# A change to a kernel

A Trainium2 kernel in raw Bass. Each change is traced through the code before it is run; then its result is given, and at the end why.

## The inputs

From the reference program:

~~~python
kernel_name = 'mk_adj_preln_d2_adj_r2_3fe8db'
~~~

The reference program's inputs, by name, type and shape:

~~~text
x: float32 [4096, 128]
adj: float32 [4096, 4096]
L0_gnn_W_msg: float32 [128, 128]
L0_gnn_b_msg: float32 [128]
L0_gnn_W_ih: float32 [384, 128]
L0_gnn_W_hh: float32 [384, 128]
L0_gnn_b_ih: float32 [384]
L0_gnn_b_hh: float32 [384]
L1_gnn_beta: float32 [1]
~~~

## The kernel

This version passes the check below. Parts that the changes do not touch are left out, as marked.

~~~python
import concourse.bass as bass
from concourse import mybir
from contextlib import ExitStack
def gnn_gru_then_masked_attention(
    nc: bass.Bass,
    x: bass.AP,
    adj: bass.AP,
    W_msg: bass.AP,
    b_msg: bass.AP,
    W_ih: bass.AP,
    W_hh: bass.AP,
    b_ih: bass.AP,
    b_hh: bass.AP,
    beta: bass.AP,
    out: bass.AP,
):
    f32, f16, i32 = mybir.dt.float32, mybir.dt.float16, mybir.dt.int32
    ALU = mybir.AluOpType
    ACT = mybir.ActivationFunctionType
    AX = mybir.AxisListType
    N, D = x.shape
    P = 128
    QD = 32
    G = 16
    NT = N // P
    R = 4
    CH = R * P
    NC = N // CH
    PIECE = 512
    NP = N // PIECE
    KB = PIECE // P
    NK = N // P
    SLOTS = 4
    NPAIR = NK // 2
    NGRP = 4
    NWHOLE, NTURN, NSPLIT = 2, 2, 4
    AHEAD = 3
    NB = 4
    W = 2 * D + 1
    LN_EPS = 1e-5
    NEG = 1e9
    H_SCALE = 2.0 ** 8
    A_SCALE = 2.0 ** 10
    Q_SCALE = 2.0 ** 8
    L_SCALE = Q_SCALE * Q_SCALE
    P_LOG_SCALE = 6.931471805599453
    adj_v = adj.rearrange("(c r p) k -> p c r k", p=P, r=R)
    adj_q = adj.rearrange("(c g r) (b a m) -> c b a r g m", r=QD, g=G, a=4, m=P)
    x_v = x.rearrange("(b p j) d -> p b (j d)", p=P, j=R)
    out_v = out.rearrange("(b p j) d -> p b j d", p=P, j=R)
    def tile_cols(ap, j):
        return ap.rearrange("p (i j) -> p j i", j=R)[:, j, :]
    ctx = ExitStack()
    with ctx:
        def sb(name, shape, dt):
            return ctx.enter_context(nc.sbuf_tensor(name, shape, dt))
        def sem(name):
            return ctx.enter_context(nc.semaphore(name))
        ring = sb("adj_ring", [P, SLOTS, R, PIECE], f32)
        xs = sb("xs", [P, NT, D], f32)
# ... lines 61 to 67 left out
        q_hi = sb("q_hi", [P, N], f16)
        q_lo = sb("q_lo", [P, N], f16)
        k_hi = sb("k_hi", [P, N], f16)
        k_lo = sb("k_lo", [P, N], f16)
        vals = sb("vals", [P, NT, W + 1], f16)
        w_nat = sb("w_nat", [P, 7, D], f32)
        wT = sb("wT", [P, 7, D], f32)
        ident = sb("ident", [P, P], f32)
# ... lines 76 to 82 left out
        p_bias = sb("p_bias", [P, 1], f32)
# ... lines 84 to 91 left out
        m_row = sb("m_row", [P, NT], f32)
        h_st = sb("h_st", [P, R, D], f32)
        hT = sb("hT", [P, CH], f32)
        aggT = sb("aggT", [P, CH], f32)
        msgT = sb("msgT", [P, CH], f32)
        rT = sb("rT", [P, CH], f32)
        zT = sb("zT", [P, CH], f32)
        tT = sb("tT", [P, CH], f32)
        nT = sb("nT", [P, CH], f32)
        dT = sb("dT", [P, CH], f32)
        x1_st = sb("x1_st", [P, R, D], f32)
        z1 = sb("z1", [P, R, D], f32)
        h1s = sb("h1s", [P, R, D], f32)
        h1n = sb("h1n", [P, R, D], f32)
        neg_mean = sb("neg_mean", [P, NT], f32)
        h_scale = sb("h_scale", [P, R], f32)
        mxo = sb("mxo", [P, NC * G], f32)
        sq = sb("sq", [P, R, D], f32)
        n2 = sb("n2", [P, R], f32)
        va2 = sb("va2", [P, 2 * R], f32)
        rs2 = sb("rs2", [P, 2 * R], f32)
        c1 = sb("c1", [P, 2 * R], f32)
        c2 = sb("c2", [P, 2 * R], f32)
        p_hi = sb("p_hi", [P, NB, CH], f16)
        p_lo = sb("p_lo", [P, NB, CH], f16)
        m_quad = sb("m_quad", [P, NC, G], f32)
        m_now = sb("m_now", [P, G], f32)
        minus_one = sb("minus_one", [P, 1], f32)
        idle = sb("idle", [P, NP + 1], f32)
        sums = sb("sums", [P, R, W], f32)
        o_den = sb("o_den", [P, R], f32)
        o_t, o_st = x1_st, h_st
        masks = h0[:, :, :].rearrange("p (s r q) d -> p s r (q d)", s=2, r=R)
        ring_q = [ring[:, s, :, :].rearrange("p r n -> p (r n)").rearrange("p (g m) -> p g m", g=G)
                  for s in range(SLOTS)]
        turned_mask = turned[:, :, :, :].rearrange("p a b n -> p (a b) n")
        ps = ctx.enter_context(nc.psum_tensor("ps", [P, 8, 512], f32))
        tile2 = [ps[:, 2 * b:2 * b + 2, :].rearrange("p a n -> p (a n)") for b in range(2)]
        AGG, G5, G6, G7 = (ps[:, b, :] for b in (4, 5, 6, 7))
        accs = [ps[:, 4 + r, :] for r in range(R)]
        s_x = [sem(f"x_loaded{g}") for g in range(2)]
        s_w = sem("weights_loaded")
        s_b = sem("biases_loaded")
        s_ring = [sem(f"ring_loaded{s}") for s in range(SLOTS)]
        s_ring1 = [sem(f"ring_loaded_again{s}") for s in range(SLOTS)]
        s_ident0 = sem("ident_zeroed")
        s_ident = sem("ident_ready")
# ... lines 139 to 183 left out
        s_vh = sem("vals_hi_ready")
        s_qkl = sem("qk_lo_ready")
        s_vl = sem("vals_lo_ready")
        s_m = sem("row_max_ready")
        s_ma = sem("mask_taken")
        s_mk = sem("mask_ready")
        s_mq = sem("odd_mask_ready")
        s_tm = sem("mask_tile_turned")
        s_am = sem("mask_added")
        s_s = sem("logits_ready")
        s_p = sem("probs_ready")
        s_pl = sem("probs_lo_ready")
        s_pv = sem("probs_used")
        s_accd = sem("acc_evacuated_by_dve")
        s_acca = sem("acc_evacuated_by_act")
        s_den = sem("denominators_inverted")
        s_o = sem("output_staged")
        s_out = sem("out_stored")
        def even(p):
            return p % 4 < 2
        def n_of(p):
            return p // 4 * 2 + p % 2
        ODD = [p for p in range(NPAIR) if not even(p)]
        GATE = 14
        def nth(c, p):
            return NPAIR // 2 * c + n_of(p)
        def tile_of(n):
            return n // 8 * 2 + n % 2, n % 8 // 2, n % 2 == 1
        block = ctx.enter_context(nc.Block())
        @block.sync
        def _(sp):
            def load(c, pc, waits, layer):
                for semaphore, value in waits:
                    sp.wait_ge(semaphore, value)
                slot = pc % SLOTS
                if pc % 2:
                    for a in range(4):
                        sp.dma_start(ring_q[slot][QD * a:QD * (a + 1), :, :],
                                     adj_q[c, pc, a, :, :, :]).then_inc((s_ring1 if layer else s_ring)[slot], 16)
                else:
                    sp.dma_start(ring[:, slot, :, :], adj_v[:, c, :, pc * PIECE:(pc + 1) * PIECE])\
                      .then_inc((s_ring1 if layer else s_ring)[slot], 16)
            def free0(c, pc):
                return [(s_mxd, NP * c + pc + 1)]
            def free1(c, pc):
                return [(s_tm if pc % 2 else s_ma, NK // 2 * c + KB * (pc // 2 + 1))]
            def before(c, pc, free):
                return free(c - 1, pc + NP - SLOTS) if pc < SLOTS else free(c, pc - SLOTS)
            for pc in range(NP):
                load(0, pc, before(0, pc, free0) if pc >= SLOTS else [], 0)
            with sp.Fori(1, NC) as c:
                for pc in range(NP):
                    load(c, pc, before(c, pc, free0), 0)
            for pc in range(NP):
                load(0, pc, before(0, pc, free1) if pc >= SLOTS else free0(NC - 1, pc + NP - SLOTS), 1)
            def store(c):
                sp.wait_ge(s_o, c + 1)
                sp.dma_start(out_v[:, c, :, :], o_st[:, :, :]).then_inc(s_out, 16)
            with sp.Fori(1, NC) as c:
                for pc in range(NP):
                    if pc == 6:
                        store(c - 1)
                    load(c, pc, before(c, pc, free1), 1)
            store(NC - 1)
            sp.wait_ge(s_out, 16 * NC)
        @block.gpsimd
        def _(pool):
            seq = [0]
            def link(ins):
                seq[0] += 1
                ins.then_inc(pool_seq, 1)
                pool.wait_ge(pool_seq, seq[0])
            nc.gpsimd.memset(ident[:, :], 0.0).then_inc(s_ident0, 1)
            pool.wait_ge(s_ident0, 1)
            nc.gpsimd.affine_select(out=ident[:, :], in_=ident[:, :], compare_op=ALU.not_equal, fill=1.0,
                                    base=0, pattern=[[-1, P]], channel_multiplier=1).then_inc(s_ident, 1)
            nc.gpsimd.memset(minus_one[:, :], -1.0)
            nc.gpsimd.memset(vals[:, :, 2 * D:2 * D + 1], H_SCALE).then_inc(s_ones, 1)
            def lo(c, p):
                n = nth(c, p)
                b = n_of(p) % NSPLIT
                pool.wait_ge(s_hi, n + 1)
                nc.gpsimd.tensor_tensor(split_lo[:, b, :], turned[:, n_of(p) % NTURN, :, :].rearrange("p j n -> p (j n)"),
                                        split_hi[:, b, :], ALU.subtract).then_inc(s_lo, 1)
            def scale_h0(m):
                pool.wait_ge(s_z0, m + 1)
                pool.wait_ge(s_rs0, min(m, 1) + 1)
                s8 = slice(8 * m, 8 * m + 8)
                nc.gpsimd.tensor_tensor(h0[:, s8, :], h0[:, s8, :], rs[:, s8].unsqueeze(2).broadcast_to([P, 8, D]),
                                        ALU.mult).then_inc(s_h0, 1)
            def stage_h(g):
                pool.wait_ge(s_h0, NGRP)
                nc.gpsimd.tensor_copy(h_st[:, :, :], h0[:, bass.ds(g * R, R), :]).then_inc(s_hst, 1)
            def gate(g, base):
                pool.wait_ge(s_nT, g + 1)
                nc.gpsimd.tensor_tensor(dT[:, :], hT[:, :], nT[:, :], ALU.subtract).then_inc(pool_seq, 1)
                pool.wait_ge(pool_seq, base + 1)
                nc.gpsimd.tensor_tensor(dT[:, :], dT[:, :], zT[:, :], ALU.mult).then_inc(pool_seq, 1)
                pool.wait_ge(pool_seq, base + 2)
                nc.gpsimd.tensor_tensor(dT[:, :], dT[:, :], nT[:, :], ALU.add).then_inc(s_g, 1)
            def h1(g):
                pool.wait_ge(s_rs, g + 1)
                nc.gpsimd.tensor_tensor(h1s[:, :, :], z1[:, :, :], h_scale[:, :].unsqueeze(2).broadcast_to([P, R, D]),
                                        ALU.mult).then_inc(s_h1, 1)
            def vals_lo(g):
                pool.wait_ge(s_vh, g + 1)
                nc.gpsimd.tensor_tensor(vals[:, bass.ds(g * R, R), 0:D], h1s[:, :, :],
                                        vals[:, bass.ds(g * R, R), D:2 * D], ALU.subtract).then_inc(s_vl, 1)
            scale_h0(0)
            for p in ODD:
                lo(0, p)
                if p == 3:
                    for m in range(1, NGRP):
                        scale_h0(m)
            stage_h(0)
            def chunk0(c, older):
                for p in ODD:
                    if p == GATE:
                        gate(c - 1, 2 * (c - 1))
                    lo(c, p)
                    if older and p == 7:
                        h1(c - 2)
                    if older and p == 11:
                        vals_lo(c - 2)
                stage_h(c)
# ... lines 309 to 311 left out
            def hold(i):
                nc.gpsimd.tensor_tensor(idle[:, i:i + 1], ident[:, 0:1], ident[:, 0:1], ALU.mult)
            def mask(c, pc):
                slot = pc % SLOTS
                if pc == 1:
                    pool.wait_ge(s_m, c + 1)
                pool.wait_ge(s_ring1[slot], 64 * (2 * c + 1 + pc // SLOTS))
                hold(pc)
                nc.gpsimd.tensor_scalar(ring[:, slot, :, :], ring[:, slot, :, :], -1.0, NEG * L_SCALE,
                                        ALU.add, ALU.mult).then_inc(pool_mask, 1)
                pool.wait_ge(pool_mask, NP // 2 * c + pc // 2 + 1)
                nc.gpsimd.tensor_tensor(ring_q[slot], ring_q[slot], m_now[:, :].unsqueeze(2)
                                        .broadcast_to([P, G, P]), ALU.subtract).then_inc(s_mq, 1)
            def output(c, first):
                pool.wait_ge(s_den, c + 1)
                nc.gpsimd.tensor_tensor(o_t[:, :, :], sums[:, :, 0:D], sums[:, :, D:2 * D], ALU.add).then_inc(pool_out, 1)
                pool.wait_ge(pool_out, 2 * c + 1)
                nc.gpsimd.tensor_tensor(o_t[:, :, :], o_t[:, :, :], o_den[:, :].unsqueeze(2).broadcast_to([P, R, D]),
                                        ALU.mult).then_inc(pool_out, 1)
                pool.wait_ge(pool_out, 2 * c + 2)
                if not first:
                    pool.wait_ge(s_out, 16 * c)
                hold(NP)
                nc.gpsimd.tensor_tensor(o_st[:, :, :], o_t[:, :, :], xs[:, bass.ds(c * R, R), :], ALU.add).then_inc(s_o, 1)
            h1(NC - 2)
            vals_lo(NC - 2)
# ... lines 338 to 342 left out
            def chunk1(c, first):
                for pc in (1, 3, 5, 7):
                    if pc == 5:
                        output(c - 1, first)
                    mask(c, pc)
# ... lines 348 to 352 left out
        def _(act):
# ... lines 354 to 370 left out
            def h_z(m):
                act.wait_ge(s_st, min(m, 1) + 1)
                for t in range(8 * m, 8 * m + 8):
                    last = nc.scalar.activation(h0[:, t, :], xs[:, t, :], ACT.Relu, bias=neg_mean[:, t:t + 1])
                last.then_inc(s_z0, 1)
            def h_hi(m):
                act.wait_ge(s_h0, m + 1)
                nc.scalar.activation(h0_hi[:, 4 * m:4 * m + 4, :], h0[:, 8 * m + 4:8 * m + 8, :], ACT.Copy,
                                     scale=H_SCALE).then_inc(s_h0hi, 1)
# ... lines 380 to 397 left out
            def take_agg(g):
                act.wait_ge(s_agg, NPAIR * (g + 1))
                nc.scalar.activation(aggT[:, :], AGG, ACT.Copy, scale=1.0 / (H_SCALE * A_SCALE)).then_inc(s_aggT, 1)
            def take_qk(g):
                act.wait_ge(s_qps, g + 1)
                nc.scalar.activation(q_hi[:, bass.ds(g * CH, CH)], G6, ACT.Copy, scale=Q_SCALE)
                nc.scalar.activation(k_hi[:, bass.ds(g * CH, CH)], G6, ACT.Copy,
                                     scale=k_scale[:, :]).then_inc(s_qk, 1)
# ... lines 406 to 418 left out
            def late(g, p):
                if p == 2:
                    act.wait_ge(s_z1, g + 1)
                    for r in range(R):
                        last = nc.scalar.activation(sq[:, r, :], z1[:, r, :], ACT.Square, accum_out=n2[:, r:r + 1])
                    last.then_inc(s_n2, 1)
                if p == 7:
                    take_qk(g)
                if p == 9:
                    act.wait_ge(s_h1, g + 1)
                    nc.scalar.activation(vals[:, bass.ds(g * R, R), D:2 * D], h1s[:, :, :], ACT.Copy).then_inc(s_vh, 1)
# ... lines 430 to 443 left out
            def chunk0(c, older, final):
                for p in range(2, NPAIR):
                    evacuate(c, p)
                    gru(c - 1, p)
                    if older:
                        late(c - 2, p)
                if not final:
                    evacuate(c + 1, 0)
                    evacuate(c + 1, 1)
                take_agg(c)
# ... lines 454 to 457 left out
            def less_one(c, m, r):
                pc = 2 * m
                if r == 0:
                    act.wait_ge(s_ring1[pc % SLOTS], 16 * (2 * c + 1 + pc // SLOTS))
                nc.scalar.activation(masks[:, m % 2, r, :], ring[:, pc % SLOTS, r, :], ACT.Identity,
                                     bias=minus_one[:, :]).then_inc(s_ma, 1)
            for p in range(2, NPAIR):
                gru(NC - 1, p)
# ... lines 466 to 471 left out
            def probs(c, n):
                U = NK * c + n
                if tile_of(n)[2]:
                    act.wait_ge(s_am, NK // 2 * c + n // 2 + 1)
                else:
                    act.wait_ge(s_s, U + 1)
                if not (isinstance(c, int) and U < NB):
                    act.wait_ge(s_pv, U - NB + 1)
                nc.scalar.activation(p_hi[:, n % NB, :], ps[:, n % NB, :], ACT.Exp,
                                     bias=p_bias[:, :], scale=1.0 / L_SCALE)
                nc.scalar.activation(ps[:, n % NB, :], ps[:, n % NB, :], ACT.Exp,
                                     bias=p_bias[:, :], scale=1.0 / L_SCALE).then_inc(s_p, 1)
            def take_sums(c, first):
                act.wait_ge(s_pv, NK * (c + 1))
                if not first:
                    act.wait_ge(s_o, c)
                for r in (2, 3):
                    nc.scalar.activation(sums[:, r, :], accs[r][:, 0:W], ACT.Copy).then_inc(s_acca, 1)
            def chunk1(c, age, final):
                for n in range(NK):
                    if age and n == 2:
                        take_sums(c - 1, age == 1)
                    probs(c, n)
                    r, m = (n + 1) % 8, (n + 1) // 8 + 1
                    if r < R and (m < NGRP or not final) and not (n < 7 and age == 0):
                        less_one(*((c, m) if m < NGRP else (c + 1, m - NGRP)), r)
            chunk1(0, 0, False)
            chunk1(1, 1, False)
            with act.Fori(2, NC - 1) as c:
                chunk1(c, 2, False)
            chunk1(NC - 1, 2, True)
            take_sums(NC - 1, False)
        @block.vector
        def _(dve):
            seq = [0]
            def link(ins):
                seq[0] += 1
                ins.then_inc(dve_seq, 1)
                dve.wait_ge(dve_seq, seq[0])
            def rsqrt(y, a, t, h, chain):
                chain(nc.vector.tensor_scalar(y.bitcast(i32), a.bitcast(i32), -0.5, float(0x5F3759DF), ALU.mult, ALU.add))
                chain(nc.vector.tensor_scalar(h, a, -0.5, None, ALU.mult))
                for _ in range(3):
                    chain(nc.vector.tensor_tensor(t, y, y, ALU.mult))
                    chain(nc.vector.tensor_tensor(t, t, h, ALU.mult))
                    chain(nc.vector.scalar_tensor_tensor(out=y, in0=t, scalar=1.5, in1=y, op0=ALU.add, op1=ALU.mult))
            def statistics(t0, t1):
                dve.wait_ge(s_x[1] if t0 else s_x[0], 16)
                for t in range(t0, t1):
                    last = nc.vector.bn_stats(stats[:, t, :], xs[:, t, :])
                link(last)
# ... lines 523 to 525 left out
                s8 = slice(t0, t1)
                nc.vector.tensor_scalar(neg_mean[:, s8], mv[:, s8, 0], -1.0, None, ALU.mult).then_inc(s_st, 1)
                link(nc.vector.tensor_scalar(va[:, s8], mv[:, s8, 1], LN_EPS, None, ALU.add))
                rsqrt(rs[:, s8], va[:, s8], nt1[:, s8], nt2[:, s8], link)
                nc.vector.tensor_scalar(rs[:, s8], rs[:, s8], 1.0, None, ALU.mult).then_inc(s_rs0, 1)
            def h_lo(m):
                dve.wait_ge(s_h0hi, m + 1)
                nc.vector.scalar_tensor_tensor(out=h0_lo[:, 4 * m:4 * m + 4, :], in0=h0[:, 8 * m + 4:8 * m + 8, :],
                                               scalar=H_SCALE, in1=h0_hi[:, 4 * m:4 * m + 4, :],
                                               op0=ALU.mult, op1=ALU.subtract).then_inc(s_h0lo, 1)
            def turn(c, p):
                n, pc, j0 = nth(c, p), p // 2, 2 * (p % 2)
                if p % 2 == 0:
                    dve.wait_ge(s_ring[pc % SLOTS], 64 * (2 * c + 1 + pc // SLOTS))
                if p >= 6 or not (isinstance(c, int) and c == 0):
                    dve.wait_ge(s_lo, n - NTURN + 1)
                nc.vector.transpose(turned[:, n_of(p) % NTURN, :, :],
                                    ring_q[pc % SLOTS].rearrange("p g (c j) -> p j g c", c=QD)
                                    [:, j0:j0 + 2, :, :]).then_inc(s_tn, 1)
            def row_max(c, pc):
                if pc % 2 == 0:
                    dve.wait_ge(s_t, nth(c, 2 * pc + 1) + 1)
                    nc.vector.tensor_reduce(mx[:, pc // 2, bass.ds(c, 1), :].rearrange("p a r -> p (a r)"),
                                            ring[:, pc % SLOTS, :, :], AX.X, ALU.max).then_inc(s_mxd, 1)
                else:
                    nc.vector.tensor_reduce(mxq[:, pc // 2, bass.ds(c * G, G)], ring_q[pc % SLOTS], AX.X,
                                            ALU.max).then_inc(s_mxd, 1)
            LINKS, NORM_LINKS = 3, 12
            def gru(g, stage):
                done = [1 if stage == "x1" else 0]
                def link_g(ins):
                    done[0] += 1
                    ins.then_inc(dve_gru, 1)
                    dve.wait_ge(dve_gru, LINKS * g + done[0])
                def link_n(ins):
                    done[0] += 1
                    ins.then_inc(dve_norm, 1)
                    dve.wait_ge(dve_norm, NORM_LINKS * g + done[0])
                if stage == "t":
                    dve.wait_ge(s_nps, g + 1)
                    link_g(nc.vector.scalar_tensor_tensor(out=tT[:, :], in0=G6, scalar=b_h[:, 2:3], in1=rT[:, :],
                                                          op0=ALU.add, op1=ALU.mult))
                    nc.vector.tensor_tensor(tT[:, :], G7, tT[:, :], ALU.add).then_inc(s_tT, 1)
                if stage == "x1":
                    x1 = xs[:, bass.ds(g * R, R), :]
                    dve.wait_ge(s_gps, g + 1)
                    nc.vector.tensor_tensor(x1_st[:, :, :], G5.rearrange("p (r d) -> p r d", r=R), x1,
                                            ALU.add).then_inc(s_x1, 1)
                    dve.wait_ge(s_x1, g + 1)
                    nc.vector.tensor_scalar(xs[:, bass.ds(g * R, 2), :], x1_st[:, 0:2, :], 1.0, None, ALU.mult)
                    for r in range(R):
                        last = nc.vector.bn_stats(stats[:, r, :], x1_st[:, r, :])
                    link_g(last)
                    nc.vector.tensor_scalar(xs[:, bass.ds(g * R + 2, 2), :], x1_st[:, 2:4, :], 1.0, None, ALU.mult)
                    for r in range(R):
                        last = nc.vector.bn_aggr(mv[:, r, :], stats[:, r, :])
                    link_g(last)
                    for r in range(R):
                        last = nc.vector.tensor_scalar(z1[:, r, :], x1_st[:, r, :], mv[:, r, 0:1], 0.0,
                                                       ALU.subtract, ALU.max)
                    last.then_inc(s_z1, 1)
                    nc.vector.tensor_scalar(va2[:, 0:R], mv[:, 0:R, 1], LN_EPS, None, ALU.add)
                if stage == "norm":
                    dve.wait_ge(s_n2, g + 1)
                    link_n(nc.vector.tensor_scalar(va2[:, R:2 * R], n2[:, :], 1e-30, None, ALU.max))
                    rsqrt(rs2[:, :], va2[:, :], c1[:, :], c2[:, :], link_n)
                    nc.vector.tensor_scalar(h_scale[:, :], rs2[:, 0:R], H_SCALE, None, ALU.mult).then_inc(s_rs, 1)
                    for r in range(R):
                        last = nc.vector.tensor_scalar(h1n[:, r, :], z1[:, r, :], rs2[:, R + r:R + r + 1], None,
                                                       ALU.mult)
                    last.then_inc(s_h1n, 1)
                if stage == "qk":
                    dve.wait_ge(s_qk, g + 1)
                    cols = bass.ds(g * CH, CH)
                    nc.vector.scalar_tensor_tensor(out=q_lo[:, cols], in0=G6, scalar=Q_SCALE, in1=q_hi[:, cols],
                                                   op0=ALU.mult, op1=ALU.subtract)
                    nc.vector.scalar_tensor_tensor(out=k_lo[:, cols], in0=G6, scalar=k_scale[:, :], in1=k_hi[:, cols],
                                                   op0=ALU.mult, op1=ALU.subtract).then_inc(s_qkl, 1)
            statistics(0, 8)
            turn(0, 2)
# ... lines 606 to 616 left out
            turn(1, 2)
            dve.wait_ge(s_b, 64)
            nc.vector.tensor_tensor(b_rz[:, :], b_i[:, 0:2], b_h[:, 0:2], ALU.add)
            nc.vector.tensor_scalar(k_scale[:, :], bt[:, :], Q_SCALE, None, ALU.mult)
            link(nc.vector.tensor_scalar(bt_neg[:, :], bt[:, :], -1.0, None, ALU.mult))
            link(nc.vector.tensor_tensor(p_bias[:, :], bt[:, :], bt_neg[:, :], ALU.max))
            nc.vector.tensor_scalar(p_bias[:, :], p_bias[:, :], -1.0, P_LOG_SCALE, ALU.mult, ALU.add).then_inc(s_bias, 1)
            def chunk0(c, older, final):
                row_max(c, 0)
# ... lines 626 to 651 left out
            gru(NC - 2, "norm")
            dve.wait_ge(s_mxd, NP * NC)
            link(nc.vector.tensor_reduce(mxo[:, :], mxq[:, :, :].rearrange("p h t -> p t h"), AX.X, ALU.max))
            mo = mxo[:, :].rearrange("p (c r q) -> p c r q", c=NC, r=R)
# ... lines 656 to 667 left out
            link(last)
            nc.vector.tensor_scalar(m_now[:, :], m_quad[:, 0, :], 1.0, None, ALU.mult).then_inc(s_m, 1)
            gru(NC - 2, "qk")
            def scale_mask(c, m, r):
                dve.wait_ge(s_ma, NK // 2 * c + KB * m + r + 1)
                last = nc.vector.tensor_scalar(masks[:, m % 2, r, :], masks[:, m % 2, r, :], NEG * L_SCALE,
                                               m_row[:, bass.ds(c * R + r, 1)], ALU.mult, ALU.subtract)
                if r == R - 1:
                    last.then_inc(s_mk, 1)
            for stage in ("t", "x1", "norm", "qk"):
                gru(NC - 1, stage)
                if stage == "t":
                    for r in range(R):
                        scale_mask(0, 0, r)
                    dve.wait_ge(s_nT, NC)
                    link(nc.vector.tensor_tensor(dT[:, :], hT[:, :], nT[:, :], ALU.subtract))
                    link(nc.vector.tensor_tensor(dT[:, :], dT[:, :], zT[:, :], ALU.mult))
                    nc.vector.tensor_tensor(dT[:, :], dT[:, :], nT[:, :], ALU.add).then_inc(s_g, 1)
                    for r in range(R):
                        scale_mask(0, 1, r)
            def turn_mask(c, i):
                slot, j = (i // KB * 2 + 1) % SLOTS, i % KB
                if j == 0:
                    dve.wait_ge(s_mq, NP // 2 * c + i // KB + 1)
                nc.vector.transpose(turned_mask[:, i % 4, :],
                                    ring_q[slot].rearrange("p g (c j) -> p j g c", c=QD)[:, j, :, :]).then_inc(s_tm, 1)
            def add_mask(c, i):
                bank = ps[:, (2 * i + 1) % NB, :]
                dve.wait_ge(s_s, NK * c + 2 * i + 2)
                dve.wait_ge(s_tm, NK // 2 * c + i + 1)
                nc.vector.tensor_tensor(bank, bank, turned_mask[:, i % 4, :], ALU.add).then_inc(s_am, 1)
            def probs_lo(c, n):
                dve.wait_ge(s_p, NK * c + n + 1)
                nc.vector.tensor_tensor(p_lo[:, n % NB, :], ps[:, n % NB, :], p_hi[:, n % NB, :],
                                        ALU.subtract).then_inc(s_pl, 1)
            def take_sums(c, first):
                dve.wait_ge(s_pv, NK * (c + 1))
                if not first:
                    dve.wait_ge(s_o, c)
                for r in (0, 1):
                    nc.vector.tensor_scalar(sums[:, r, :], accs[r][:, 0:W], 1.0, None, ALU.mult).then_inc(s_accd, 1)
            def invert(c):
                dve.wait_ge(s_accd, 2 * (c + 1))
                dve.wait_ge(s_acca, 2 * (c + 1))
                nc.vector.reciprocal(o_den[:, :], sums[:, :, 2 * D]).then_inc(s_den, 1)
            def chunk1(c, age, final):
                for n in range(NK):
                    i = n // 2 + 1
                    if n % 2 and (i < NK // 2 or not final):
                        add_mask(*((c, i) if i < NK // 2 else (c + 1, i - NK // 2)))
                    if n + 1 < NK or not final:
                        probs_lo(*((c, n + 1) if n + 1 < NK else (c + 1, 0)))
                    i += 2
                    if n % 2 and (i < NK // 2 or not final):
                        turn_mask(*((c, i) if i < NK // 2 else (c + 1, i - NK // 2)))
                    r, m = n % 8, n // 8 + 1
                    if r < R and (m < NGRP or not final) and not (m == 1 and age == 0):
                        scale_mask(*((c, m) if m < NGRP else (c + 1, m - NGRP)), r)
                    if n == 19 and not final:
                        nc.vector.tensor_scalar(m_now[:, :], m_quad[:, bass.ds(c + 1, 1), :].rearrange("p a m -> p (a m)"),
                                                1.0, None, ALU.mult).then_inc(s_m, 1)
                    if age and n == 1:
                        invert(c - 1)
                take_sums(c, age == 0)
            for i in range(3):
                turn_mask(0, i)
            add_mask(0, 0)
            probs_lo(0, 0)
            chunk1(0, 0, False)
            with dve.Fori(1, NC - 1) as c:
                chunk1(c, 1, False)
            chunk1(NC - 1, 1, True)
            invert(NC - 1)
        @block.tensor
        def _(pe):
            def block_T(dst, src, first=True):
                return nc.tensor.matmul(dst, lhsT=src, rhs=ident[:, :], start=first, stop=True,
                                        is_transpose=True, skip_group_check=True)
            pe.wait_ge(s_w, 48)
            pe.wait_ge(s_ident, 1)
            for i in range(7):
                last = block_T(ps[:, 6 + i // 4, (i % 4) * P:(i % 4 + 1) * P], w_nat[:, i, :])
            last.then_inc(s_wps, 1)
            def transposes(c, p):
                n, pc = nth(c, p), p // 2
                if p % 2 == 0:
                    pe.wait_ge(s_ring[pc % SLOTS], 16 * (2 * c + 1 + pc // SLOTS))
                if p >= 4 or not (isinstance(c, int) and c == 0):
                    pe.wait_ge(s_w32, n - 1)
                for b in range(2):
                    for r in range(R):
                        last = block_T(tile2[p % 2][:, b * CH + r * P:b * CH + (r + 1) * P],
                                       tile_cols(ring[:, pc % SLOTS, r, :], 2 * (p % 2) + b))
                last.then_inc(s_t, 1)
            def aggregate(c, p):
                n, first_chunk = nth(c, p), isinstance(c, int) and c == 0
                if first_chunk and p % 2 == 0:
                    pe.wait_ge(s_h0 if even(p) else s_h0lo, p // 4 + 1)
                pe.wait_ge(s_w32 if even(p) else s_lo, n + 1)
                if p == 0 and not first_chunk:
                    pe.wait_ge(s_aggT, c)
                for b in range(2):
                    k, cols = 2 * p + b, slice(b * CH, (b + 1) * CH)
# ... lines 771 to 780 left out
                last.then_inc(s_agg, 1)
            def gru(g, p, older=True):
                if p == 1:
                    pe.wait_ge(s_hst, g + 1)
                    if older:
                        pe.wait_ge(s_x1, g)
                    for r in range(R):
                        last = block_T(tile_cols(G5, r), h_st[:, r, :])
                    last.then_inc(s_hTps, 1)
                if p == 2:
                    pe.wait_ge(s_aggT, g + 1)
                    nc.tensor.matmul(G7, lhsT=wT[:, 0, :], rhs=aggT[:, :], start=True, stop=True).then_inc(s_mps, 1)
                if p == 5:
                    pe.wait_ge(s_msg, g + 1)
                    for gate, dst in ((0, G7), (1, G5)):
                        nc.tensor.matmul(dst, lhsT=wT[:, 1 + gate, :], rhs=msgT[:, :], start=True, stop=False)
                        last = nc.tensor.matmul(dst, lhsT=wT[:, 4 + gate, :], rhs=hT[:, :], start=False, stop=True)
                    last.then_inc(s_rzps, 1)
                if p == 8:
                    pe.wait_ge(s_rz, g + 1)
                    if older:
                        pe.wait_ge(s_qkl, g)
                    nc.tensor.matmul(G6, lhsT=wT[:, 6, :], rhs=hT[:, :], start=True, stop=True)
                    nc.tensor.matmul(G7, lhsT=wT[:, 3, :], rhs=msgT[:, :], start=True, stop=True).then_inc(s_nps, 1)
                if p == 12:
                    pe.wait_ge(s_g, g + 1)
                    for r in range(R):
                        last = block_T(G5[:, r * P:(r + 1) * P], tile_cols(dT[:, :], r))
                    last.then_inc(s_gps, 1)
            def late(g, p):
                if p == 4:
                    pe.wait_ge(s_h1n, g + 1)
                    for r in range(R):
                        last = block_T(tile_cols(G6, r), h1n[:, r, :])
                    last.then_inc(s_qps, 1)
            def chunk0(c, age, final):
                for p in range(NPAIR):
                    if even((p + 3) % NPAIR) and not (final and p + 3 >= NPAIR):
                        transposes(c if p + 3 < NPAIR else c + 1, (p + 3) % NPAIR)
                    aggregate(c, p)
                    if age >= 1:
                        gru(c - 1, p, older=age >= 2)
                    if age >= 2:
                        late(c - 2, p)
            pe.wait_ge(s_wsb, 2)
            transposes(0, 0)
            transposes(0, 1)
# ... lines 828 to 836 left out
            def logits(c, n):
                pc, j, odd = tile_of(n)
                U = NK * c + n
                if not odd and j == 0:
                    pe.wait_ge(s_mk, NGRP * c + pc // 2 + 1)
                if not (isinstance(c, int) and U < NB):
                    pe.wait_ge(s_pl, U - NB + 1)
                bank = ps[:, n % NB, :]
                if not odd:
# ... lines 846 to 853 left out
            def weigh(c, n):
                pc, j, _ = tile_of(n)
                pe.wait_ge(s_pl, NK * c + n + 1)
                for r in range(R):
                    if n == 0 and not (isinstance(c, int) and c == 0):
                        pe.wait_ge(s_accd if r < 2 else s_acca, 2 * c - 1 + r % 2)
                    hi = (tile_cols(p_hi[:, n % NB, :], r), 0)
                    lo = (tile_cols(p_lo[:, n % NB, :], r), D)
# ... lines 862 to 864 left out
                                                skip_group_check=True)
                last.then_inc(s_pv, 1)
            def chunk1(c, final):
                for n in range(NK):
                    if n + AHEAD < NK:
                        logits(c, n + AHEAD)
                    elif not final:
                        logits(c + 1, n + AHEAD - NK)
                    weigh(c, n)
            pe.wait_ge(s_qkl, NC)
            pe.wait_ge(s_vl, NC)
            pe.wait_ge(s_ones, 1)
            for n in range(AHEAD):
                logits(0, n)
            chunk1(0, False)
            with pe.Fori(1, NC - 1) as c:
                chunk1(c, False)
            chunk1(NC - 1, True)
_INS = ["x", "adj", "L0_gnn_W_msg", "L0_gnn_b_msg", "L0_gnn_W_ih", "L0_gnn_W_hh", "L0_gnn_b_ih", "L0_gnn_b_hh",
        "L1_gnn_beta"]
_OUTS = [((4096, 128), "float32")]
def kernel(**inputs):
    import numpy as _np
    import concourse.bacc as _bacc
    from concourse import mybir as _mybir
    from concourse.bass_utils import run_bass_kernel_spmd as _run
    nc = _bacc.Bacc("TRN2", target_bir_lowering=False, num_devices=1)
    arrays, args = {}, []
    for name in _INS:
        a = _np.ascontiguousarray(inputs[name])
        arrays[f"in_{name}_dram"] = a
        args.append(nc.dram_tensor(f"in_{name}_dram", a.shape, _mybir.dt.from_np(a.dtype), kind="ExternalInput").ap())
    for i, (shape, dtype) in enumerate(_OUTS):
        dt = _mybir.dt.from_np(_np.dtype(dtype))
        args.append(nc.dram_tensor(f"out_{i}_dram", shape, dt, kind="ExternalOutput").ap())
    gnn_gru_then_masked_attention(nc, *args)
    r = _run(nc, [arrays], core_ids=[0])
    return r.results[0]["out_0_dram"]
~~~

## The check

Each version is built for the chip and then run in the instruction-level simulator with its race detector on. The run must end, and the outputs must be finite and agree with the reference within bounds. A version can fail by a data race, a semaphore race, a deadlock, NaN or inf, wrong values, a read of memory that it has not written, or a refusal by the build. The simulator fills memory that was never written with NaN and refuses most reads of bytes that still belong to an earlier tile.

## Change 1, to the kernel above

~~~diff
--- before.py
+++ after.py
@@ -38,6 +38,8 @@
     NB = 4
     W = 2 * D + 1
     LN_EPS = 1e-5
+    EPS = 1e-7
+    NORM_INV_MAX = 0.7071
     NEG = 1e9
     H_SCALE = 2.0 ** 8
     A_SCALE = 2.0 ** 10
@@ -117,6 +119,12 @@
         m_quad = sb("m_quad", [P, NC, G], f32)
         m_now = sb("m_now", [P, G], f32)
         minus_one = sb("minus_one", [P, 1], f32)
+        norm_inv = sb("norm_inv", [P, NT], f32)
+        norm_t = sb("norm_t", [P, R], f32)
+        worst = sb("worst", [P, QD], f32)
+        worst_t = sb("worst_t", [P, QD], f32)
+        flag = sb("flag", [P, 1], i32)
+        idle_v = sb("idle_v", [P, 1], f32)
         idle = sb("idle", [P, NP + 1], f32)
         sums = sb("sums", [P, R, W], f32)
         o_den = sb("o_den", [P, R], f32)
@@ -199,6 +207,21 @@
         s_den = sem("denominators_inverted")
         s_o = sem("output_staged")
         s_out = sem("out_stored")
+        s_flag = sem("eps_flag_ready")
+        pool_norm = sem("pool_norm")
+        dve_gen = sem("gen_dve")
+        s_gring = sem("gen_ring_loaded")
+        s_gma = sem("gen_mask_taken")
+        s_gmk = sem("gen_mask_ready")
+        s_gdiag = sem("gen_diagonals_ready")
+        s_gbc = sem("gen_norms_broadcast")
+        s_gs = sem("gen_products_ready")
+        s_gl = sem("gen_logits_ready")
+        s_gp = sem("gen_probs_ready")
+        s_gpl = sem("gen_probs_lo_ready")
+        s_gpv = sem("gen_probs_used")
+        s_gacc = sem("gen_acc_evacuated")
+        s_go = sem("gen_output_staged")
         def even(p):
             return p % 4 < 2
         def n_of(p):
@@ -246,6 +269,16 @@
                     load(c, pc, before(c, pc, free1), 1)
             store(NC - 1)
             sp.wait_ge(s_out, 16 * NC)
+            sp.wait_ge(s_flag, 1)
+            with sp.If(sp.value_load(flag[0:1, 0:1], min_val=0, max_val=1) > 0):
+                with sp.Fori(0, NC) as c:
+                    for pc in range(NP):
+                        sp.wait_ge(s_gma, NP * c + pc + 1)
+                        sp.dma_start(ring[:, 0, :, :], adj_v[:, c, :, pc * PIECE:(pc + 1) * PIECE])\
+                          .then_inc(s_gring, 16)
+                    sp.wait_ge(s_go, c + 1)
+                    sp.dma_start(out_v[:, c, :, :], o_st[:, :, :]).then_inc(s_out, 16)
+                sp.wait_ge(s_out, 2 * 16 * NC)
         @block.gpsimd
         def _(pool):
             seq = [0]
@@ -285,6 +318,10 @@
                 pool.wait_ge(s_rs, g + 1)
                 nc.gpsimd.tensor_tensor(h1s[:, :, :], z1[:, :, :], h_scale[:, :].unsqueeze(2).broadcast_to([P, R, D]),
                                         ALU.mult).then_inc(s_h1, 1)
+                nc.gpsimd.tensor_tensor(norm_t[:, :], va2[:, 0:R], rs2[:, 0:R], ALU.mult).then_inc(pool_norm, 1)
+                pool.wait_ge(pool_norm, 2 * g + 1)
+                nc.gpsimd.tensor_tensor(norm_inv[:, bass.ds(g * R, R)], norm_t[:, :], rs2[:, R:2 * R],
+                                        ALU.mult).then_inc(pool_norm, 1)
             def vals_lo(g):
                 pool.wait_ge(s_vh, g + 1)
                 nc.gpsimd.tensor_tensor(vals[:, bass.ds(g * R, R), 0:D], h1s[:, :, :],
@@ -501,6 +538,14 @@
                 chunk1(c, 2, False)
             chunk1(NC - 1, 2, True)
             take_sums(NC - 1, False)
+            act.wait_ge(s_flag, 1)
+            with act.If(act.value_load(flag[0:1, 0:1], min_val=0, max_val=1) > 0):
+                with act.Fori(0, NC) as c:
+                    for n in range(NK):
+                        act.wait_ge(s_gl, NK * c + n + 1)
+                        nc.scalar.activation(p_hi[:, 0, :], ps[:, 0, :], ACT.Exp, bias=p_bias[:, :], scale=1.0 / L_SCALE)
+                        nc.scalar.activation(ps[:, 0, :], ps[:, 0, :], ACT.Exp, bias=p_bias[:, :],
+                                             scale=1.0 / L_SCALE).then_inc(s_gp, 1)
         @block.vector
         def _(dve):
             seq = [0]
@@ -584,6 +629,8 @@
                         last = nc.vector.tensor_scalar(z1[:, r, :], x1_st[:, r, :], mv[:, r, 0:1], 0.0,
                                                        ALU.subtract, ALU.max)
                     last.then_inc(s_z1, 1)
+                    if not (isinstance(g, int) and g == 0):
+                        dve.wait_ge(pool_norm, 2 * g)
                     nc.vector.tensor_scalar(va2[:, 0:R], mv[:, 0:R, 1], LN_EPS, None, ALU.add)
                 if stage == "norm":
                     dve.wait_ge(s_n2, g + 1)
@@ -728,7 +775,21 @@
                                                 1.0, None, ALU.mult).then_inc(s_m, 1)
                     if age and n == 1:
                         invert(c - 1)
+                    if age == 0 and n == 14:
+                        choose_path()
                 take_sums(c, age == 0)
+            def choose_path():
+                dve.wait_ge(s_vl, NC)
+                link(nc.vector.memset(worst[:, :], 0.0))
+                link(nc.vector.tensor_reduce(worst[:, 0:1], norm_inv[:, :], AX.X, ALU.max))
+                link(nc.vector.transpose(worst_t[:, :], worst[:, :]))
+                link(nc.vector.tensor_reduce(worst[:, 0:1], worst_t[:, :], AX.X, ALU.max))
+                for a in range(4):
+                    last = nc.vector.tensor_scalar(worst_t[0:1, a:a + 1], worst[QD * a:QD * a + 1, 0:1], 1.0, None,
+                                                   ALU.mult)
+                link(last)
+                link(nc.vector.tensor_reduce(worst[0:1, 0:1], worst_t[0:1, 0:4], AX.X, ALU.max))
+                nc.vector.tensor_scalar(flag[0:1, :], worst[0:1, 0:1], NORM_INV_MAX, None, ALU.is_gt).then_inc(s_flag, 1)
             for i in range(3):
                 turn_mask(0, i)
             add_mask(0, 0)
@@ -738,6 +799,64 @@
                 chunk1(c, 1, False)
             chunk1(NC - 1, 1, True)
             invert(NC - 1)
+            diag, ones, a_row, fac = (t[:, :] for t in (hT, rT, msgT, tT))
+            diag = diag.rearrange("p (r n) -> p r n", r=R)
+            GEN_LINKS = NP + 3 * NK + 5
+            def general(c):
+                done = [0]
+                def link_c(ins):
+                    done[0] += 1
+                    ins.then_inc(dve_gen, 1)
+                    dve.wait_ge(dve_gen, GEN_LINKS * c + done[0] + 2)
+                for r in range(R):
+                    last = nc.vector.tensor_scalar(diag[:, r, :], ident[:, :], norm_inv[:, bass.ds(c * R + r, 1)], None,
+                                                   ALU.mult)
+                last.then_inc(s_gdiag, 1)
+                dve.wait_ge(s_gbc, c + 1)
+                link_c(nc.vector.tensor_scalar(a_row, ps[:, 2, :], EPS, None, ALU.mult))
+                for pc in range(NP):
+                    dve.wait_ge(s_gring, 16 * (NP * c + pc + 1))
+                    link_c(nc.vector.tensor_scalar(masks[:, 0, :, :], ring[:, 0, :, :], -1.0, NEG * L_SCALE,
+                                                   ALU.add, ALU.mult))
+                    for r in range(R):
+                        last = nc.vector.tensor_scalar(masks[:, 0, r, :], masks[:, 0, r, :],
+                                                       m_row[:, bass.ds(c * R + r, 1)], None, ALU.subtract)
+                        if r == 0:
+                            last.then_inc(s_gma, 1)
+                    last.then_inc(s_gmk, 1)
+                    for j in range(KB):
+                        n = KB * pc + j
+                        dve.wait_ge(s_gs, NK * c + n + 1)
+                        link_c(nc.vector.tensor_scalar(fac, a_row, norm_inv[:, n:n + 1], 1.0, ALU.mult, ALU.add))
+                        link_c(nc.vector.reciprocal(fac, fac))
+                        link_c(nc.vector.tensor_tensor(fac, ps[:, 1, :], fac, ALU.mult))
+                        nc.vector.tensor_tensor(ps[:, 0, :], ps[:, 0, :], fac, ALU.add).then_inc(s_gl, 1)
+                        dve.wait_ge(s_gp, NK * c + n + 1)
+                        nc.vector.tensor_tensor(p_lo[:, 0, :], ps[:, 0, :], p_hi[:, 0, :], ALU.subtract).then_inc(s_gpl, 1)
+                dve.wait_ge(s_gpv, NK * (c + 1))
+                for r in range(R):
+                    last = nc.vector.tensor_scalar(sums[:, r, :], accs[r][:, 0:W], 1.0, None, ALU.mult)
+                link_c(last)
+                nc.vector.tensor_scalar(idle_v[:, :], minus_one[:, :], 1.0, None, ALU.mult).then_inc(s_gacc, 1)
+                link_c(nc.vector.reciprocal(o_den[:, :], sums[:, :, 2 * D]))
+                link_c(nc.vector.tensor_tensor(o_t[:, :, :], sums[:, :, 0:D], sums[:, :, D:2 * D], ALU.add))
+                for r in range(R):
+                    last = nc.vector.tensor_scalar(o_t[:, r, :], o_t[:, r, :], o_den[:, r:r + 1], None, ALU.mult)
+                link_c(last)
+                dve.wait_ge(s_out, 16 * (NC + c))
+                nc.vector.tensor_tensor(o_st[:, :, :], o_t[:, :, :], xs[:, bass.ds(c * R, R), :], ALU.add).then_inc(s_go, 1)
+                assert done[0] == GEN_LINKS, done
+            dve.wait_ge(s_flag, 1)
+            with dve.If(dve.value_load(flag[0:1, 0:1], min_val=0, max_val=1) > 0):
+                dve.wait_ge(s_o, NC)
+                nc.vector.memset(ones, 1.0).then_inc(dve_gen, 1)
+                dve.wait_ge(dve_gen, 1)
+                nc.vector.tensor_scalar(idle_v[:, :], minus_one[:, :], 1.0, None, ALU.mult).then_inc(s_gacc, 1)
+                nc.vector.tensor_scalar(fac[:, 0:1], minus_one[:, :], 1.0, None, ALU.mult).then_inc(s_gma, 1)
+                nc.vector.tensor_scalar(fac[:, 1:2], minus_one[:, :], 1.0, None, ALU.mult).then_inc(dve_gen, 1)
+                dve.wait_ge(dve_gen, 2)
+                with dve.Fori(0, NC) as c:
+                    general(c)
         @block.tensor
         def _(pe):
             def block_T(dst, src, first=True):
@@ -880,6 +999,40 @@
             with pe.Fori(1, NC - 1) as c:
                 chunk1(c, False)
             chunk1(NC - 1, True)
+            def general(c):
+                pe.wait_ge(s_gdiag, c + 1)
+                for r in range(R):
+                    last = nc.tensor.matmul(tile_cols(ps[:, 2, :], r), lhsT=rT[:, 0:P], rhs=hT[:, r * P:(r + 1) * P],
+                                            start=True, stop=True, skip_group_check=True)
+                last.then_inc(s_gbc, 1)
+                for n in range(NK):
+                    pc, j = n // KB, n % KB
+                    if j == 0:
+                        pe.wait_ge(s_gmk, NP * c + pc + 1)
+                    for r in range(R):
+                        block_T(ps[:, 0, r * P:(r + 1) * P], tile_cols(masks[:, 0, r, :], j))
+                    qc = bass.ds(c * CH, CH)
+                    for kk, qq in ((k_hi, q_hi), (k_hi, q_lo), (k_lo, q_hi)):
+                        last = nc.tensor.matmul(ps[:, 1, :], lhsT=tile_cols(kk[:, pc * PIECE:(pc + 1) * PIECE], j),
+                                                rhs=qq[:, qc], start=(qq is q_hi and kk is k_hi), stop=(kk is k_lo))
+                    last.then_inc(s_gs, 1)
+                    pe.wait_ge(s_gpl, NK * c + n + 1)
+                    if n == 0:
+                        pe.wait_ge(s_gacc, c + 1)
+                    for r in range(R):
+                        hi = (tile_cols(p_hi[:, 0, :], r), 0)
+                        lo = (tile_cols(p_lo[:, 0, :], r), D)
+                        for i, (weights, col) in enumerate((hi, lo) if n == 0 else (lo, hi)):
+                            last = nc.tensor.matmul(accs[r][:, col:W], lhsT=weights, rhs=vals[:, n, col:W],
+                                                    start=(n == 0 and i == 0), stop=(n == NK - 1 and i == 1),
+                                                    skip_group_check=True)
+                    last.then_inc(s_gpv, 1)
+            pe.wait_ge(s_flag, 1)
+            with pe.If(pe.value_load(flag[0:1, 0:1], min_val=0, max_val=1) > 0):
+                pe.wait_ge(s_acca, 2 * NC)
+                pe.wait_ge(s_accd, 2 * NC)
+                with pe.Fori(0, NC) as c:
+                    general(c)
 _INS = ["x", "adj", "L0_gnn_W_msg", "L0_gnn_b_msg", "L0_gnn_W_ih", "L0_gnn_W_hh", "L0_gnn_b_ih", "L0_gnn_b_hh",
         "L1_gnn_beta"]
 _OUTS = [((4096, 128), "float32")]
~~~

### Trace

1. Hunks in order.
- Constants EPS and NORM_INV_MAX.
- SBUF: norm_inv [P,32] f32, norm_t [P,4], worst and worst_t [P,32], flag [P,1] i32, idle_v [P,1].
- 15 semaphores: s_flag, pool_norm, dve_gen and twelve `s_g*`.
- SP: wait on s_flag, then an `If` with adjacency reloads into ring slot 0 and output stores.
- Pool `h1`: two extra multiplies, reading va2 and rs2, writing norm_t and norm_inv.
- ACT: an `If` with two Exp per tile on PSUM bank 0.
- DVE `x1`: a wait on pool_norm before va2 is rewritten.
- DVE: `choose_path` at n == 14 of chunk1(0); then an `If` with `general`.
- PE: an `If` with `general`, using banks 0, 1, 2 and 4 to 7.

2. Space. New bytes per partition: 128+16+128+128+4+4 = 408. Lines 61 to 67, 76 to 82 and 84 to 91 are left out, so no total can be formed; growth is small. Printed and left-out semaphores stay below the 256 on the core, of which some are reserved.

3. Meaning of norm_inv. The `norm` stage makes rs2[0:R] = 1/sqrt(va) and rs2[R:2R] = 1/sqrt(n2), with n2 the sum of squares of z1. Then va·rs·rs_n = sqrt(va)/|z1| = 1/|h1|. `rsqrt` writes only y, t, h (rs2, c1, c2), so va2 still holds its input.

4. Does Pool read va2 and rs2 only once written? `pool.wait_ge(s_rs, g + 1)` is met by the h_scale op, after every link_n of rsqrt. The va2[:,0:R] write is earlier on DVE and was itself passed by those links. The inner read of norm_t follows `pool.wait_ge(pool_norm, 2 * g + 1)`: g=0 waits 1, g=1 waits 3, g=7 waits 15, with two increments per trip. Exact.

5. Can DVE overwrite them too early? x1(g) waits `pool_norm >= 2*g` before va2: g=1 waits 2, g=7 waits 14, so both multiplies of g-1 have completed. The rs2 rewrite comes in the later norm(g) on the same engine. norm_t's next write follows s_rs of g+1, itself after that DVE wait, so its overwrite is ordered as well.

6. Does that wait close a cycle? In chunk0(c) on Pool, h1(c-2) stands at p == 7 and gate(c-1) at p == 14. x1(c-1) waits s_gps, which needs s_g from gate(c-1); Pool already had to pass h1(c-2). For g=7 the blend is on DVE, but h1(NC-2) waits only s_rs = 7, given by `gru(NC - 2, "norm")` printed before the last gru stages. DVE's chunk0 is partly left out, yet the s_gps chain holds whatever its order. No cycle.

7. choose_path. It is defined after chunk1 but before the first call, so the closure resolves. `dve.wait_ge(s_vl, NC)` asks for vals_lo(7), which comes after h1(7) by data: s_vh needs s_h1. The Pool call sites for g=7 are in left-out lines, but PE itself waits `s_vl, NC` before any logits, so the value must arrive. Is norm_inv's last slice complete then? vals_lo is a later Pool instruction; the Trainium skill's GPSIMD page says instruction N+1 may start on one core before others end N. Each core finishes its share of N before starting N+1, and completion is counted over all eight cores, so vals_lo's increment covers all shares of norm_inv. Closed.

8. choose_path data. memset fills worst; reduce writes column 0; transpose puts the 32 values of each block in row 32a of worst_t; reduce gives each block's maximum at partition 32a. Four one-partition copies go from starts 0, 32, 64, 96 to partition 0: one SBUF tensor input each, quadrant starts. The columns of worst_t overwritten were read by a linked reduce. The final reduce reads four columns after link(last). Each read-after-write has a dve_seq wait, as the Trainium skill's VectorE page requires on one engine. The call occurs once, only with age == 0, outside Fori, so the Python seq counter stays valid.

9. Flag. is_gt on fp32 gives 0 or 1 converted to i32, within max_val=1. SP, ACT, DVE and PE each wait s_flag >= 1 before value_load; s_flag has one increment. For layer-normed, rectified rows of 128 elements, |h1| is near 8 and norm_inv near 0.125, below 0.7071; the branch should usually be skipped, and then the old output stands. The input values are not printed, so the branch is traced too.

10. Link count in general: a_row 1, masks 8, three per tile 96, tail 4: 109. GEN_LINKS = 8+96+5 = 109. The assert holds. dve_gen starts at 2 (memset, fac column 1); trip 0's first wait is 3, trip 1's is 112 = 109+1+2. Exact.

11. Branch entry. DVE waits s_o = NC, PE waits s_acca and s_accd = 16 each, so the banks are evacuated. SP's first load waits s_gma = 1, issued after s_o. Ring slot 0 was last read by ACT's masks, far earlier in that chain. hT, rT, msgT and tT were last read by gru stages long finished. `ones` is awaited on dve_gen before s_gdiag, so PE's read of rT is covered.

12. Branch middle. Ring slot: load k+1 waits the increment on the r == 0 subtract, which follows the linked ring read. Masks: the rewrite for pc+1 follows s_gs of the last tile, after PE's transposes. Bank 0: PE writes, s_gs, DVE adds, s_gl, ACT exponentiates, s_gp, DVE subtracts, s_gpl, PE again: strict alternation. Bank 1 is read before s_gl and rewritten after s_gpl. p_hi of tile n+1 needs s_gl, hence s_gs of n+1, after the weigh matmuls of n; the TensorE page says matmuls complete in order. Bank 2 is read before the chunk's first s_gl and rewritten only next chunk.

13. Branch accumulators. At n=0 hi starts over 0:W, lo adds D:W; later tiles add both. s_gacc is 1 at entry and c+2 after trip c, so `c + 1` is right. o_st for trip c waits s_out = 16*(8+c): 128 first, already stored; 240 last. SP ends on 256. Each DVE op has at most one PSUM tensor, and no Pool op touches PSUM.

14. Is an added operand illegal? fp32 writes to PSUM, two-input SBUF ops all starting at partition 0, fp32 32x32 transpose: none breaks a rule. minus_one was written by Pool at the start and reaches DVE through later Pool signals.

15. Weighing. No fault was found. The riskiest new access is Pool's read of va2 and rs2 against DVE's next rewrite, closed by `dve.wait_ge(pool_norm, 2 * g)`. The rest of the risk lies in left-out allocations and in the builder's handling of the branches. The forecast is a pass.

Verdict before the run: it passes the check (chance of passing: 84 in 100).

### Result

The version passed the check.

## Why change 1 passed

A near version failed with a data race:

~~~text
RaceCondition: Single-core race (core 0)
WRITE(va2) without proper synchronization with prior op READ(va2) which is Pool instruction #132, but this WRITE is only synchronized with Pool instructions through #131.
Prior Instruction I-631 :  PL TensorTensor out=[dt.float32@norm_t_set:[[4, 128], [1, 4]]] in=[dt.float32@va2_set:[[8, 128], [1, 4]], dt.float32@rs2_set:[[8, 128], [1, 4]]] op=AluOpType.mult  update:S[pool_norm]++1
[cut]
~~~

From that version to this one:

~~~diff
--- before.py
+++ after.py
@@ -320,6 +320,7 @@
                                         ALU.mult).then_inc(s_h1, 1)
                 nc.gpsimd.tensor_tensor(norm_t[:, :], va2[:, 0:R], rs2[:, 0:R], ALU.mult).then_inc(pool_norm, 1)
-                pool.wait_ge(pool_norm, g + 1)
-                nc.gpsimd.tensor_tensor(norm_inv[:, bass.ds(g * R, R)], norm_t[:, :], rs2[:, R:2 * R], ALU.mult)
+                pool.wait_ge(pool_norm, 2 * g + 1)
+                nc.gpsimd.tensor_tensor(norm_inv[:, bass.ds(g * R, R)], norm_t[:, :], rs2[:, R:2 * R],
+                                        ALU.mult).then_inc(pool_norm, 1)
             def vals_lo(g):
                 pool.wait_ge(s_vh, g + 1)
@@ -629,4 +630,6 @@
                                                        ALU.subtract, ALU.max)
                     last.then_inc(s_z1, 1)
+                    if not (isinstance(g, int) and g == 0):
+                        dve.wait_ge(pool_norm, 2 * g)
                     nc.vector.tensor_scalar(va2[:, 0:R], mv[:, 0:R, 1], LN_EPS, None, ALU.add)
                 if stage == "norm":
~~~

The easiest place to break was the new Pool read of `va2` and `rs2` in `h1(g)`, on buffers that DVE rewrites one trip later. The second multiply now also increments `pool_norm`, so trip g-1 ends at 2g. `dve.wait_ge(pool_norm, 2 * g)` stands before the `va2` write and so waits for both multiplies. The `rs2` rewrite in `norm` comes later on DVE and is covered by the same wait.

The near version had no such DVE wait, and its second multiply signalled nothing. Its message names the WRITE of `va2` against Pool instruction #132, the `norm_t` multiply that reads `va2` and `rs2`. The write was ordered only through #131, likely the `h1s` multiply just before it.

The trip is likely g = 7. For g = 1 to 6, x1(g) needs `s_gps`, hence `s_g` from Pool's `gate(g)`, which is issued after `h1(g-1)`. For g = 7, DVE computes the blend itself, so that cover is missing.

The Pool wait also had to change from g + 1 to 2g + 1, because each trip now increments twice. The deciding rule, from the message, is that a write must be synchronized with the instruction of another engine that last read the bytes; the values come from the code.

On a chip. No chip run of this version is shown, and a pass in the simulator leaves that open.

The trace in hindsight. Step 5 decided it, with the waits 2 at g = 1 and 14 at g = 7, and step 15 named the same line. Step 6 noticed that the g = 7 blend is on DVE, but used it only against a cycle and not to show where the wait is needed. The recounts agree: 15 semaphores, 408 bytes, 109 links, first waits 3 and 112, and `s_out` at 128, 240 and 256. The semaphore total in step 2, the chunk0 order in step 6 and the finished gru stages in step 11 rest partly on left-out lines. The pass settles the doubts over build, space and cycle. It does not show whether the `If` body was entered, so the waits of steps 10 to 13 stay reasoning: not run, as far as the output shows.

To carry over. When another engine gains a read of a buffer that is rewritten each trip, check that the rewrite is ordered, directly or through other engines, after the last such read, above all in a final trip where work moves to another engine. Recount every wait on a semaphore that gains an increment.
